# A change to a kernel

A Trainium2 kernel in raw Bass. Each change is traced through the code before it is run; then its result is given, and at the end why.

## The inputs

The reference program's inputs, by name, type and shape:

~~~text
x: float32 [8, 112, 256]
ctx_512: float32 [8, 375, 128]
L0_attn_Wih_q: float32 [1024, 256]
L0_attn_Whh_q: float32 [1024, 256]
L0_attn_b_q: float32 [1024]
L0_attn_Wih_k: float32 [1024, 256]
L0_attn_Whh_k: float32 [1024, 256]
L0_attn_b_k: float32 [1024]
L0_attn_Wq1: float32 [64, 256]
L0_attn_bq1: float32 [64]
L0_attn_Wq2: float32 [1024, 64]
L0_attn_bq2: float32 [1024]
L0_attn_Wk1: float32 [64, 256]
L0_attn_bk1: float32 [64]
L0_attn_Wk2: float32 [256, 64]
L0_attn_bk2: float32 [256]
L0_attn_Wv: float32 [256, 256]
L0_attn_bv: float32 [256]
L0_attn_Wo: float32 [256, 1024]
L0_xattn_Wq: float32 [256, 256]
L0_xattn_bq: float32 [256]
L0_xattn_Wk: float32 [128, 256]
L0_xattn_bk: float32 [256]
L0_xattn_Wv: float32 [128, 256]
L0_xattn_bv: float32 [256]
L0_ffn_w_gate: int32 [768, 256]
L0_ffn_w_up: int32 [768, 256]
L0_ffn_w_down: int32 [256, 768]
L1_attn_Wq: float32 [256, 256]
L1_attn_bq: float32 [256]
L1_attn_Wk: float32 [256, 256]
L1_attn_bk: float32 [256]
L1_attn_Wv: float32 [256, 256]
L1_attn_bv: float32 [256]
L1_attn_Wo: float32 [256, 256]
L1_attn_bo: float32 [256]
L1_xattn_Wq: float32 [256, 256]
L1_xattn_bq: float32 [256]
L1_xattn_Wk: float32 [128, 256]
L1_xattn_bk: float32 [256]
L1_xattn_Wv: float32 [128, 256]
L1_xattn_bv: float32 [256]
L1_xattn_Wo: float32 [256, 256]
L1_xattn_bo: float32 [256]
L1_ffn_gate_w: float32 [9, 256]
L1_ffn_dyn_gate_w: float32 [8, 128, 256]
L1_ffn_dyn_up_w: float32 [8, 128, 256]
L1_ffn_dyn_down_w: float32 [8, 256, 128]
L1_ffn_sh_gate_w: float32 [1, 512, 256]
L1_ffn_sh_up_w: float32 [1, 512, 256]
L1_ffn_sh_down_w: float32 [1, 256, 512]
L2_attn_Wq: float32 [256, 1024]
L2_attn_Wk: float32 [256, 512]
L2_attn_Wv: float32 [256, 512]
L2_attn_Wo: float32 [1024, 256]
L2_xattn_ln1_g: float32 [256]
L2_xattn_ln1_b: float32 [256]
L2_xattn_ln2_g: float32 [256]
L2_xattn_ln2_b: float32 [256]
L2_xattn_a1_wq: float32 [16, 256, 32]
L2_xattn_a1_wk: float32 [16, 256, 32]
L2_xattn_a1_wv: float32 [16, 256, 32]
L2_xattn_a1_li1_w: float32 [512, 256]
L2_xattn_a1_li1_b: float32 [256]
L2_xattn_a1_lnx_g: float32 [256]
L2_xattn_a1_lnx_b: float32 [256]
L2_xattn_a1_lny_g: float32 [256]
L2_xattn_a1_lny_b: float32 [256]
L2_xattn_a1_ln3_g: float32 [256]
L2_xattn_a1_ln3_b: float32 [256]
L2_xattn_a1_li2_w: float32 [256, 1024]
L2_xattn_a1_li2_b: float32 [1024]
L2_xattn_a1_li3_w: float32 [1024, 256]
L2_xattn_a1_li3_b: float32 [256]
L2_xattn_a2_wq: float32 [16, 256, 32]
L2_xattn_a2_wk: float32 [16, 128, 32]
L2_xattn_a2_wv: float32 [16, 128, 32]
L2_xattn_a2_li1_w: float32 [512, 256]
L2_xattn_a2_li1_b: float32 [256]
L2_xattn_a2_lnx_g: float32 [256]
L2_xattn_a2_lnx_b: float32 [256]
L2_xattn_a2_lny_g: float32 [128]
L2_xattn_a2_lny_b: float32 [128]
L2_xattn_a2_ln3_g: float32 [256]
L2_xattn_a2_ln3_b: float32 [256]
L2_xattn_a2_li2_w: float32 [256, 1024]
L2_xattn_a2_li2_b: float32 [1024]
L2_xattn_a2_li3_w: float32 [1024, 256]
L2_xattn_a2_li3_b: float32 [256]
L2_ffn_w1_w: float32 [1024, 256]
L2_ffn_w1_s: float32 [1024]
L2_ffn_w2_w: float32 [1024, 256]
L2_ffn_w2_s: float32 [1024]
L2_ffn_h1_w: float32 [1024, 1024]
L2_ffn_h1_s: float32 [1024]
L2_ffn_h2_w: float32 [1024, 1024]
L2_ffn_h2_s: float32 [1024]
L2_ffn_w3_w: float32 [256, 1024]
L2_ffn_w3_s: float32 [256]
L3_attn_Wp: float32 [256, 40]
L3_attn_bp: float32 [40]
L3_attn_Wv: float32 [256, 256]
L3_attn_Wo: float32 [256, 256]
L3_xattn_Wq: float32 [256, 256]
L3_xattn_Wkv: float32 [512, 128]
L3_xattn_Wo: float32 [256, 256]
L3_ffn_gate_w: float32 [1024, 256]
L3_ffn_up_w: float32 [1024, 256]
L3_ffn_down_w: float32 [256, 1024]
L3_ffn_s_in: float32 [1]
L3_ffn_s_in_down: float32 [1]
~~~

## The kernel

This version passes the check below. Parts that the changes do not touch are left out, as marked.

~~~python
import numpy as np
import concourse.bass as bass
import concourse.mybir as mybir
from concourse.alu_op_type import AluOpType as ALU
F32 = mybir.dt.float32
BF16 = mybir.dt.bfloat16
I32 = mybir.dt.int32
ACT = mybir.ActivationFunctionType
AX = mybir.AxisListType.X
P = 128
B, S, D = 8, 112, 256
T = B * S
KD = D // P
CK, CD = 375, 128
CC = 3
CR = CK // CC
# ... lines 17 to 20 left out
CHUNKS = [(c * CR, CR) for c in range(CC)]
class Signal:
    def __init__(self, nc, stack, name, step=1):
        self.sem = stack.enter_context(nc.semaphore(name))
        self.step, self.sent, self.base = step, 0, 0
    def up(self):
        self.sent += self.step
        return self.sem, self.step
    def __call__(self, n):
        return self.sem, self.base + n * self.step
    def now(self):
        return self.sem, self.sent
    def count(self):
        return (self.sent - self.base) // self.step
class Signals:
    def __init__(self, nc, stack):
        self.every = []
        def new(name):
            self.every.append(Signal(nc, stack, name))
            return self.every[-1]
        self.stage_done = new("stage_done")
        self.vstep = new("vstep")
        self.gstep = new("gstep")
        self.astep = new("astep")
        self.stat_ready = new("stat_ready")
        self.rstd_ready = new("rstd_ready")
        self.xn_ready = new("xn_ready")
        self.xT_full = new("xT_full")
        self.xT_ready = new("xT_ready")
        self.q_full = new("q_full")
        self.q_ready = new("q_ready")
        self.qm_ready = new("qm_ready")
        self.k_full = new("k_full")
        self.k_ready = new("k_ready")
# ... lines 55 to 60 stand in the diff
        self.divided = new("divided")
        self.pt_full = new("pt_full")
        self.pt_ready = new("pt_ready")
        self.pt_v = new("pt_v")
        self.pt_a = new("pt_a")
        self.val_full = new("val_full")
        self.own_ready = new("own_ready")
        self.o_ready = new("o_ready")
        self.oT_full = new("oT_full")
        self.oT_ready = new("oT_ready")
# ... lines 71 to 128 left out
        self.zeroed = new("zeroed")
# ... lines 130 to 147 left out
        self.mem, self.start, self.at, self.end = mem, start, start, start + words
    def take(self, *dims, dt=F32, parts=P):
        n = int(np.prod(dims))
        words = n if dt in (F32, I32) else (n + 1) // 2
        a = self.mem[0:parts, self.at:self.at + words]
        self.at += words
        assert self.at <= self.end, (self.at, self.end)
        if dt is not F32:
            a = a.bitcast(dt)
        names = "abcde"[:len(dims)]
        if len(dims) > 1:
            a = a.rearrange(f"p ({' '.join(names)}) -> p {' '.join(names)}",
                            **{c: d for c, d in zip(names, dims)})
        return a
# ... lines 162 to 165 left out
    def take(*dims, dt=F32, parts=P):
        n = int(np.prod(dims))
        n = n if dt is not BF16 else (n + 1) // 2
        for r in regions:
            if r.at + n <= r.end:
                return r.take(*dims, dt=dt, parts=parts)
        raise AssertionError(("no room for", dims))
    return take
class Core:
    def __init__(self, nc, stack, ins, layouts, out):
        self.nc, self.stack, self.ins, self.layouts, self.out = nc, stack, ins, layouts, out
# ... lines 177 to 179 left out
        mem = stack.enter_context(nc.sbuf_tensor("memory", [P, words], F32))
        ps = stack.enter_context(nc.psum_tensor("banks", [P, 8, 512], F32))
        self.mem, self.banks = mem, ps
        self.bank = lambda n, parts=P, cols=512: ps[0:parts, n, 0:cols]
# ... lines 184 to 190 left out
        self.A = Region(mem, whole.at, 22528)
# ... lines 192 to 194 left out
        self.ahead, self.ahead_stats = whole.take(D, parts=S), whole.take(16, parts=S)
# ... lines 196 to 199 left out
        self.stats = self.small.take(16, parts=S)
# ... lines 201 to 205 left out
        self.bank_free = {}
        self.at = {}
        self.ring, self.ring_at = (), 0
    def load(self, pack, region):
# ... lines 210 to 216 left out
        self.nc.sync.dma_start(dst if dt is F32 else dst.bitcast(dt), self.ins[pack]).then_inc(*landed.up())
        return arrays
    def fill(self, n, read):
        if n in self.bank_free:
            self.nc.tensor.wait_ge(*self.bank_free[n])
        self.bank_free[n] = read
    def next_bank(self, key, read):
        n = self.ring[self.ring_at % len(self.ring)]
        self.ring_at += 1
        self.fill(n, read)
        self.at[key] = n
        return n
    def project(self, out, weights, acts):
        n = len(weights)
        for i in range(n):
            ins = self.nc.tensor.matmul(out, weights[i], acts[i], start=i == 0, stop=i == n - 1)
        return ins
    def tp(self, out, in_):
        n = in_.shape[0]
        return self.nc.tensor.transpose(out, in_, self.ident[0:n, 0:n])
# ... lines 237 to 260 left out
    SP, PE, A, V, G = nc.sync, nc.tensor, nc.scalar, nc.vector, nc.gpsimd
# ... lines 262 to 266 left out
    k.ident, k.causal, k.upper, k.spread = c["ident"], c["causal"], c["upper"], c["spread"]
    k.rows16, k.rows32, k.rows64 = c["rows16"], c["rows32"], c["rows64"]
    k.prefix, k.ones, k.turn8 = c["prefix"], c["ones"], c["turn8"]
# ... lines 270 to 280 left out
    nc, s, V, st = k.nc, k.s, k.nc.vector, k.stats4
# ... lines 282 to 295 left out
def norm_half_turned(k, xT, before, first=0):
    s, V = k.s, k.nc.vector
# ... lines 298 to 310 left out
    s, G = k.s, k.nc.gpsimd
# ... lines 312 to 314 left out
        ins = G.tensor_tensor(k.ahead, k.ahead, rows[0:S, n, :], op)
# ... lines 316 to 319 left out
    rows, cols = (P, CK) if name == "ctxT" else (CR, CC * P)
    k.nc.sync.dma_start(k.first_ctx[0:rows, 0:cols], k.ins[name][0]).then_inc(*k.first_landed.up())
def norm_half_pool(k, before):
    s, G, st = k.s, k.nc.gpsimd, k.stats4
# ... lines 324 to 326 left out
def norm_half_pe(k, xn, before, first=0):
    s, PE = k.s, k.nc.tensor
# ... lines 329 to 337 left out
class Attention:
    H, nk, hd = 16, S, 16
    mask = keepT = None
# ... lines 341 to 344 left out
    prologue, epilogue = (), ()
    out_tiles = KD
    key_step, v_bias, bo = 1, True, False
    ahead = 0
# ... lines 349 to 352 left out
        self.G = self.H // self.Q
# ... lines 354 to 360 left out
        self.ring = (3,) if self.wide and self.H > 1 else (1, 2, 3) if self.wide else (2, 3)
# ... lines 362 to 365 left out
        rows = Region(k.mem, k.small.at, 96)
        self.bufs = bufs
        for u in bufs:
            u["nmax"], u["total"], u["inv"] = (rows.take(16, parts=S) for _ in range(3))
    def order(self):
        for kind, i in self.prologue:
# ... lines 372 to 391 left out
        for kind, i in self.epilogue:
# ... lines 393 to 403 left out
        s, PE = self.s, self.nc.tensor
# ... lines 405 to 424 left out
    def pe(self):
        k, s, PE = self.k, self.s, self.nc.tensor
        H, Q, G, C, nk, hd = self.H, self.Q, self.G, self.C, self.nk, self.hd
        k.ring, k.ring_at = self.ring, 0
        self.pe_begin()
        for step, b, i in self.order():
            u = self.bufs[b % 2]
            if step == "scores":
# ... lines 433 to 442 left out
                pairs = self.score(u, n)
# ... lines 444 to 529 left out
    def pe_more(self, step, b, i, u):
        pass
    def wait_keys(self, b):
        self.nc.tensor.wait_ge(*self.s.xT_ready(b + 1))
    def key_source(self):
        return [self.xT[:, j, :] for j in range(KD)]
    def act(self):
        k, s, A = self.k, self.s, self.nc.scalar
        H, Q, G, C, nk = self.H, self.Q, self.G, self.C, self.nk
        self.act_begin()
        for step, b, i in self.order():
            u = self.bufs[b % 2]
            if step == "scores" and self.wide:
# ... lines 543 to 546 left out
                A.activation(self.P_both[gi % 2][:, n % Q, :], k.bank((b * H + n) % 3, S, nk), ACT.Exp,
                             bias=u["nmax"][:, n:n + 1], scale=1.0,
# ... lines 549 to 581 left out
    def act_more(self, step, b, i, u):
        pass
    def dve(self):
        k, s, nc, V = self.k, self.s, self.nc, self.nc.vector
        H, Q, G, C, nk, hd = self.H, self.Q, self.G, self.C, self.nk, self.hd
        self.dve_begin()
        for step, b, i in self.order():
# ... lines 589 to 668 left out
                V.tensor_copy(self.oT[:, t0:t0 + n, :], k.bank(k.at["oT", b, i], P, n * S).rearrange(
                    "p (t s) -> p t s", t=n)).then_inc(*s.oT_ready.up())
# ... lines 671 to 692 left out
    def dve_more(self, step, b, i, u):
        pass
    def dve_query(self, b, u, ps):
        s, V = self.s, self.nc.vector
# ... lines 697 to 706 left out
        s, V = self.s, self.nc.vector
# ... lines 708 to 712 left out
        s, V, x = self.s, self.nc.vector, self.k.x[:, b, :]
# ... lines 714 to 720 left out
        s, V, st = self.s, self.nc.vector, self.k.stats
# ... lines 722 to 728 left out
        s, V, st = self.s, self.nc.vector, self.k.stats
# ... lines 730 to 734 left out
        k, s, G = self.k, self.s, self.nc.gpsimd
        self.pool_begin()
        norms = 0
        for step, b, i in self.order():
# ... lines 739 to 754 left out
    def pool_more(self, step, b, i, u):
        pass
# ... lines 757 to 759 left out
    second = ()
    def __init__(self, k):
        super().__init__(k)
        self.ring = (4, 5, 7)
# ... lines 764 to 768 left out
    def take_tiled(self, take, bufs):
        self.take_common(take, bufs)
        self.R, self.inv = take(self.tiles, S), take(self.H * self.hd, parts=S)
    def order(self):
        groups = [(b, g) for b in range(B) for g in range(4)]
        for kind, i in self.prologue:
# ... lines 775 to 778 left out
        for kind, i, b in self.second:
            yield kind, b, i
        for at, (b, g) in enumerate(groups):
# ... lines 782 to 802 left out
        for kind, i in self.epilogue:
            yield kind, B - 1, i
    def slot(self, u, g, r):
        rows = slice(32 * r, 32 * r + 32)
# ... lines 807 to 810 left out
        k, s, PE = self.k, self.s, self.nc.tensor
# ... lines 812 to 866 left out
        gi, n = 4 * b + i, self.head(i, r)
# ... lines 868 to 871 left out
        k, s, A = self.k, self.s, self.nc.scalar
# ... lines 873 to 895 left out
                   k.bank(k.at["inverse", b], P, self.tiles * S)).then_inc(*s.r_ready.up())
# ... lines 897 to 899 left out
        k, s, V = self.k, self.s, self.nc.vector
# ... lines 901 to 933 left out
    def pool_more(self, step, b, i, u):
        s, G = self.s, self.nc.gpsimd
        if step == "parity":
            for u in self.bufs:
                G.memset(u["v"], 0.0).then_inc(*s.zeroed.up())
        elif step == "share":
            G.wait_ge(*s.share_ready(b + 1))
            if b:
                G.wait_ge(*s.r_full(b))
            G.tensor_copy(self.inv.rearrange("p (n d) -> p n d", n=16),
                          u["inv"].unsqueeze(2).broadcast_to([S, 16, self.hd])).then_inc(*s.inv_ready.up())
        else:
            super().pool_more(step, b, i, u)
    def take_parity(self, take):
        self.parity = take(2)
        self.q_bias = take(2, KD) if "bq" in self.w else None
    def dve_parity(self):
        k, s, V = self.k, self.s, self.nc.vector
        V.tensor_reduce(self.parity, k.rows16.rearrange("p (r m) -> p m r", m=2), AX, ALU.add).then_inc(*s.vstep.up())
        V.wait_ge(*s.vstep.now())
        V.tensor_scalar(self.parity, self.parity, self.scale, None, ALU.mult).then_inc(*s.vstep.up())
        V.wait_ge(*s.vstep.now())
        if self.q_bias is not None:
            for m in range(2):
                ins = V.tensor_scalar(self.q_bias[:, m, :], self.w["bq"], self.parity[:, m:m + 1], None, ALU.mult)
            ins.then_inc(*s.vstep.up())
            V.wait_ge(*s.vstep.now())
    def dve_query(self, b, u, ps):
        s, V = self.s, self.nc.vector
# ... lines 963 to 973 left out
        s, V = self.s, self.nc.vector
        if not self.par:
            return super().dve_value(u, i, rows, bk)
        of = lambda a, m: a.rearrange("p (n m d) -> p n m d", m=2, d=16)[:, :, m, :]
# ... lines 978 to 985 left out
        s, V = self.s, self.nc.vector
# ... lines 987 to 1001 left out
        self.ring = (6, 7)
# ... lines 1003 to 1005 left out
        rows = Region(k.mem, k.small.at, 96)
        self.bufs = bufs
        for u in bufs:
            u["nmax"], u["total"], u["inv"] = (rows.take(16, parts=S) for _ in range(3))
        self.R, self.inv = take(self.tiles, S), take(self.H * self.hd, parts=S)
# ... lines 1011 to 1016 left out
        for kind, i, b in self.second:
# ... lines 1018 to 1034 left out
        for kind, i in self.tail:
# ... lines 1036 to 1039 left out
        k, s, PE = self.k, self.s, self.nc.tensor
# ... lines 1041 to 1078 left out
        k, s, A = self.k, self.s, self.nc.scalar
# ... lines 1080 to 1099 left out
        k, s, V = self.k, self.s, self.nc.vector
# ... lines 1101 to 1116 left out
                          k.bank(k.at["inverse", b], P, self.tiles * S)).then_inc(*s.r_ready.up())
# ... lines 1118 to 1125 left out
    def pool_more(self, step, b, i, u):
        s, G = self.s, self.nc.gpsimd
        if step == "weights" and self.keep is not None:
            G.wait_ge(*s.exp_done(16 * b + 4 * i + 4))
            G.tensor_tensor(self.P_all[:, i], self.P_all[:, i], self.keep[0:S, :].unsqueeze(1).broadcast_to([S, 4, S]),
                            ALU.mult).then_inc(*s.masked.up())
        else:
            super().pool_more(step, b, i, u)
# ... lines 1134 to 1140 left out
        self.bias = k.load("l0a_bias", k.biases)
# ... lines 1142 to 1149 left out
        self.xn = wk.take(HALF, D, parts=S)
# ... lines 1151 to 1158 left out
        at = lambda first, n: flat[:, first - 3 * n * B:first + n * B].rearrange("p (s c) -> p s c", s=4)
# ... lines 1160 to 1167 left out
        k, s, PE, GT, w, whh = self.k, self.s, self.nc.tensor, self.GT, self.w, self.whh
        norm_half_pe(k, self.xn, 0, first=4)
# ... lines 1170 to 1209 left out
        k, s, A = self.k, self.s, self.nc.scalar
# ... lines 1211 to 1240 left out
        src = self.xW[:, l, t, 6 * B:8 * B] if last else self.xW[:, l, t, 0:6 * B]
        self.nc.scalar.copy(self.slots[l][last][:, 3, :], src).then_inc(*self.s.xw_in.up())
    def pool(self):
        k, s, G = self.k, self.s, self.nc.gpsimd
# ... lines 1245 to 1266 left out
        k, s, V, GT = self.k, self.s, self.nc.vector, self.GT
# ... lines 1268 to 1315 left out
class Causal(Attention):
# ... lines 1317 to 1326 left out
    def pe(self):
# ... lines 1328 to 1330 left out
        for step, b, i in self.order():
            n = self.units * b + i
            if step == "sc":
# ... lines 1334 to 1336 left out
                for j in range(4):
                    for h in range(2):
                        q, kT = self.score(b, i, h, j)
# ... lines 1340 to 1355 left out
    def act(self):
        k, s, A = self.k, self.s, self.nc.scalar
        for step, b, i in self.order():
            n = self.units * b + i
            if step == "exp":
                for h in range(2):
# ... lines 1362 to 1364 left out
                    for j in range(4):
                        at, weights = 4 * h + j, self.P[n % 2][:, h, j, :]
                        A.activation(weights, weights, ACT.Exp,
                                     bias=self.nmax[n % 2][:, at:at + 1], scale=1.0,
# ... lines 1369 to 1371 left out
    def dve(self):
        k, s, V = self.k, self.s, self.nc.vector
        self.dve_begin()
        for step, b, i in self.order():
            n = self.units * b + i
            if step == "max":
# ... lines 1378 to 1384 left out
                for h in range(2):
                    V.wait_ge(*s.masked(2 * n + h + 1))
                    V.tensor_reduce(self.nmax[n % 2][:, 4 * h:4 * h + 4], self.P[n % 2][:, h], AX, ALU.max,
                                    negate=True).then_inc(*s.nmax_ready.up())
# ... lines 1389 to 1414 left out
    def pool_more(self, step, b, i):
        pass
class L0Attn(Causal):
# ... lines 1418 to 1431 left out
    def order(self):
        for c in range(-1, B + 3):
            for step, i, lag in self.EVEN + self.ODD:
                if 0 <= c - lag < B:
                    yield step, c - lag, i
# ... lines 1437 to 1439 left out
    def score(self, b, i, h, j):
        rows = slice(64 * h, 64 * h + 64)
        return self.q[b % 2][rows, 4 * i + j, :], self.kT[b % 2][rows, 2 * i + j // 2, :]
    def pe_more(self, step, b, i):
# ... lines 1444 to 1479 left out
    def act_more(self, step, b, i):
        k, s, A = self.k, self.s, self.nc.scalar
        if step == "values":
            n = 2 * b + i
            A.wait_ge(*s.val_full(n + 1))
            if b >= 2:
                A.wait_ge(*s.y_full(b - 1))
            A.copy(self.oT[b % 2][:, 4 * i:4 * i + 4, :].rearrange("p t s -> p (t s)"),
                   k.bank(6 + n % 2, P, 4 * S)).then_inc(*s.oT_ready.up())
# ... lines 1489 to 1492 left out
    def dve_more(self, step, b, i):
# ... lines 1494 to 1527 left out
class CrossL0(Attention):
# ... lines 1529 to 1544 left out
    def order(self):
        for n in range(B + 3):
            for step, lag in self.SLOT:
                last = {"fT": HALF, "fstats": HALF, "convert": 3}
                if 0 <= n - lag < last.get(step, B):
                    yield step, n - lag
# ... lines 1551 to 1561 left out
    def pe(self):
# ... lines 1563 to 1565 left out
        for step, b in self.order():
# ... lines 1567 to 1579 left out
            elif step == "keys":
                PE.wait_ge(*k.ctx(b + 1))
                for t in range(KD):
                    bank = k.next_bank(("keys", b, t), s.k_ready(KD * b + t + 1))
                    PE.matmul(k.bank(bank, P, CK), w["wk"][:, 0, t * P:(t + 1) * P], ctx, start=True,
                              stop=True).then_inc(*s.k_full.up())
# ... lines 1586 to 1600 left out
            elif step == "sc":
                PE.wait_ge(*s.q_ready(b + 1))
                PE.wait_ge(*s.k_ready(KD * (b + 1)))
                k.fill(b % 2, s.exp_done(b + 1))
                k.project(k.bank(b % 2, S, CK), [self.q[b % 2][:, j, :] for j in range(KD)],
                          [self.kT[b % 2][:, j, :] for j in range(KD)]).then_inc(*s.sc_full.up())
            elif step == "turn":
                PE.wait_ge(*s.exp_done(b + 1))
# ... lines 1609 to 1612 left out
            elif step == "values":
                PE.wait_ge(*s.pt_ready(b + 1))
                PE.wait_ge(*s.v_ready(2 * (b + 1)))
                k.fill(6 + b % 2, s.y_read(b + 1))
                k.project(k.bank(6 + b % 2, S, D), [self.PT[0:CR, c, :] for c in range(CC)],
                          [self.v[b % 3][0:CR, c, :] for c in range(CC)]).then_inc(*s.val_full.up())
    def act(self):
        k, s, A = self.k, self.s, self.nc.scalar
        A.wait_ge(*k.landed["l0x"].now())
        for step, b in self.order():
# ... lines 1623 to 1632 left out
            elif step == "convert":
                A.wait_ge(*k.landed["l0f"].now())
                A.activation(*self.conversions[b], ACT.Copy, scale=1.0 / 127.0)
            elif step == "keys":
                if b >= 2:
                    A.wait_ge(*s.sc_full(b - 1))
                for t in range(KD):
                    A.wait_ge(*s.k_full(KD * b + t + 1))
                    A.activation(self.kT[b % 2][:, t, :], k.bank(k.at["keys", b, t], P, CK), ACT.Identity,
                                 bias=self.w["bk"][:, t:t + 1], scale=1.0).then_inc(*s.k_ready.up())
            elif step == "sc":
                A.wait_ge(*s.nmax_ready(b + 1))
# ... lines 1645 to 1647 left out
                A.activation(self.P[b % 2], k.bank(b % 2, S, CK), ACT.Exp, bias=self.nmax[b % 2], scale=1.0,
                             accum_out=self.total[b % 2]).then_inc(*s.exp_done.up())
    def dve(self):
        k, s, V, w = self.k, self.s, self.nc.vector, self.w
        V.wait_ge(*k.landed["l0x"].now())
        for step, b in self.order():
            if step == "stats":
# ... lines 1655 to 1670 left out
            elif step == "q":
                V.wait_ge(*s.q_full(b + 1))
                if b >= 2:
                    V.wait_ge(*s.sc_full(b - 1))
                V.tensor_tensor(self.q[b % 2], k.bank(k.at["q", b], P, KD * S).rearrange("p (t s) -> p t s", t=KD),
                                w["bq"].unsqueeze(2).broadcast_to([P, KD, S]), ALU.add).then_inc(*s.q_ready.up())
            elif step == "v":
                if b >= 3:
                    V.wait_ge(*s.val_full(b - 2))
                for part, n in enumerate((2, 1)):
                    V.wait_ge(*s.v_full(2 * b + part + 1))
                    V.tensor_tensor(self.v[b % 3][0:CR, 2 * part:2 * part + n, :],
                                    k.bank(k.at["v", b, part], CR, n * D).rearrange("p (c d) -> p c d", c=n),
                                    w["bv"][0:CR, :].unsqueeze(1).broadcast_to([CR, n, D]),
                                    ALU.add).then_inc(*s.v_ready.up())
            elif step == "sc":
                V.wait_ge(*s.sc_full(b + 1))
                V.tensor_reduce(self.nmax[b % 2], k.bank(b % 2, S, CK), AX, ALU.max,
                                negate=True).then_inc(*s.nmax_ready.up())
            elif step == "inv":
                V.wait_ge(*s.exp_done(b + 1))
                V.reciprocal(self.inv[b % 2], self.total[b % 2]).then_inc(*s.inv_ready.up())
            elif step == "turn":
                V.wait_ge(*s.pt_full(b + 1))
                if b:
                    V.wait_ge(*s.val_full(b))
                V.tensor_copy(self.PT[0:CR].rearrange("p c s -> p (c s)"),
                              k.bank(k.at["turn", b], CR, CC * S)).then_inc(*s.pt_ready.up())
            elif step == "add":
                x = k.x[:, b, :]
                V.wait_ge(*s.val_full(b + 1))
# ... lines 1702 to 1704 left out
    def pool(self):
        k, s, G = self.k, self.s, self.nc.gpsimd
        for step, b in self.order():
            if step == "stats":
                G.wait_ge(*s.stat_ready(b + 1))
                G.tensor_tensor(k.stats[:, 9:10], k.stats[:, 8:9], k.minus_half[0:S, :],
                                ALU.pow).then_inc(*s.rstd_ready.up())
            elif step == "fstats":
                st = self.fst
                G.wait_ge(*s.ctx_stat(b + 1))
                if b:
                    G.wait_ge(*s.fT_full(b))
                G.tensor_tensor(st[:, 9:10], st[:, 8:9], k.minus_half[0:S, :], ALU.pow).then_inc(*s.ctx_rstd.up())
                G.wait_ge(*s.ctx_rstd(b + 1))
                G.tensor_scalar(self.fn, k.x[:, b, :], st[:, 6:7], st[:, 9:10], ALU.subtract,
                                ALU.mult).then_inc(*s.fn_ready.up())
# ... lines 1721 to 1744 stand in the diff
            if b > 1:
                SP.wait_ge(*k.ctx(b - 1))
            if b > 2:
                SP.wait_ge(*s.v_ready(CC * (b - 1)))
            SP.dma_start(self.ctx[:, b % 2, :], k.ins["ctxT"][b]).then_inc(*k.ctx.up())
    def pe_begin(self):
        self.nc.tensor.wait_ge(*self.k.landed[self.pack].now())
    def act_begin(self):
        self.nc.scalar.wait_ge(*self.k.landed[self.pack].now())
    def dve_begin(self):
        k, s, V = self.k, self.s, self.nc.vector
        V.wait_ge(*k.landed[self.pack].now())
    def wait_keys(self, b):
        self.batch = b
        self.nc.tensor.wait_ge(*(self.k.ctx(b) if b else self.k.first_landed.now()))
    def key_source(self):
        return [self.ctx[:, self.batch % 2, :] if self.batch else self.k.first_ctx[:, 0:CK]]
class CrossL3(Cross):
    def __init__(self, k):
        super().__init__(k, "l3x")
        self.row_stats = Region(k.mem, k.small.at + 112, 16).take(16, parts=S)
    def order(self):
# ... lines 1767 to 1775 stand in the diff
        if step == "row":
            V.wait_ge(*s.y_read(b + 1))
            if b:
                V.wait_ge(*s.cn_ready(b))
            norm_row_stats(self.k, b, self.row_stats, s.ctx_stat)
        else:
            super().dve_more(step, b, i, u)
    def pool_more(self, step, b, i, u):
        s = self.s
        if step == "row":
            norm_row(self.k, b, self.row_stats, s.ctx_stat(b + 1), s.ctx_rstd).then_inc(*s.cn_ready.up())
        else:
            super().pool_more(step, b, i, u)
class L1Attn(TiledSelf):
    hd = 16
    scale, k_pieces, key_step, share, near, qm = 0.25, 1, 2, 0.6, True, None
    ahead = 1
    prologue = (("xT", 0), ("parity", 0), ("stats", 0, 1), ("k", 0), ("q", 0), ("xn", 0, 1))
    second = (("v", 0, 0), ("xT", 0, 1))
    plan = ((("y", 0, -1), ("k", 0, 1), ("stats", 0, 2)), (("q", 0, 1), ("near", 0, 0)), (("xn", 0, 2),),
            (("v", 0, 1), ("xT", 0, 2)), ())
    tail = (("y", 0),)
    def __init__(self, k):
        super().__init__(k)
# ... lines 1800 to 1802 left out
        self.oT, self.y_sb = take(KD, S), take(D, parts=S)
        self.take_self(take, [dict(q=take(2, KD, S), kT=take(KD, S), v=take(1, 2, D, parts=S), near=take(KD, S))
                              for _ in range(2)])
        self.take_parity(take)
        self.w_q, self.w_k, self.w_v, self.w_out = w["wq"], w["wk"], w["wv"], w["wo"]
        self.k_bias, self.v_bias, self.bo = w["bk"], w["bv"], w["bo"]
# ... lines 1809 to 1816 left out
    def pe_more(self, step, b, i, u):
        k, s, PE = self.k, self.s, self.nc.tensor
        if step == "near":
            PE.wait_ge(*s.v_ready(b + 1))
            bank = k.next_bank(("near", b), s.near_ready(b + 1))
            for t in range(KD):
                for m in range(2):
                    ins = PE.matmul(k.bank(bank, P, KD * S)[:, t * S:(t + 1) * S], u["v"][:, 0, m, t * P:(t + 1) * P],
                                    k.spread[0:S, :], start=m == 0, stop=m == 1)
            ins.then_inc(*s.near_full.up())
        else:
            super().pe_more(step, b, i, u)
    def act_more(self, step, b, i, u):
        k, s, A = self.k, self.s, self.nc.scalar
        if step == "near":
            A.wait_ge(*s.near_full(b + 1))
            A.copy(u["near"].rearrange("p t s -> p (t s)"),
                   k.bank(k.at["near", b], P, KD * S)).then_inc(*s.near_ready.up())
        else:
            super().act_more(step, b, i, u)
    def pool_more(self, step, b, i, u):
        s, G = self.s, self.nc.gpsimd
        if step == "norm":
            G.wait_ge(*s.near_ready(b + 1))
            G.wait_ge(*s.o_ready(b + 1))
            G.tensor_tensor(self.oT, self.oT, u["near"], ALU.add).then_inc(*s.oT_ready.up())
        else:
            super().pool_more(step, b, i, u)
class L2Attn(Causal):
    KV = 4
    SLOT = (("y", 0, 4), ("turn", 0, 3), ("sc", 0, 2), ("max", 0, 2), ("stats", 0, 0), ("exp", 0, 2), ("rot", 0, 1),
            ("values", 0, 3), ("rot", 1, 1), ("xn", 0, 0), ("rot", 2, 1), ("v", 0, 1), ("xT", 0, 0), ("inv", 0, 2))
    def __init__(self, k):
        super().__init__(k)
# ... lines 1851 to 1854 left out
        self.q, self.kT = [take(8, S) for _ in range(2)], [take(self.KV, S) for _ in range(2)]
        self.v, self.oT = [take(self.KV * P, parts=S) for _ in range(3)], [take(8, S)] * 2
# ... lines 1857 to 1860 left out
    def order(self):
        for n in range(B + 4):
            for step, i, lag in self.SLOT:
                if (step in ("stats", "xn")) <= n - lag < B:
                    yield step, n - lag, i
            if n in (6, 7, 10, 11):
                yield "ahead", 0, (6, 7, 10, 11).index(n)
# ... lines 1868 to 1873 left out
    def score(self, b, i, h, j):
        n = 4 * h + j
        return self.q[b % 2][:, n, :], self.kT[b % 2][:, n // 2, :]
    def turned(self, b, i):
        q, kT = self.q[b % 2], self.kT[b % 2]
        return (q[:, 0:4], q[:, 4:8], kT)[i], (1, 0, 1)[i]
    def pe_more(self, step, b, i):
# ... lines 1881 to 1904 left out
        elif step == "values":
            PE.wait_ge(*s.v_ready(b + 1))
            for h in range(2):
# ... lines 1908 to 1913 left out
                ins.then_inc(*s.val_full.up())
    def act_more(self, step, b, i):
        k, s, A = self.k, self.s, self.nc.scalar
        if step == "turn":
            for h in range(2):
                A.wait_ge(*s.pt_full(2 * b + h + 1))
                if b:
                    A.wait_ge(*s.val_full(2 * (b - 1) + h + 1))
                self.copy_turned(A.copy, b, h).then_inc(*s.pt_ready.up())
        elif step == "values":
            for h in range(2):
                A.wait_ge(*s.val_full(2 * b + h + 1))
                if b:
                    A.wait_ge(*s.y_full(b))
                A.copy(self.oT[b % 2][:, 4 * h:4 * h + 4, :].rearrange("p t s -> p (t s)"),
                       k.bank(6 + h, P, 4 * S)).then_inc(*s.oT_ready.up())
        elif step == "v":
            A.wait_ge(*s.v_full(b + 1))
            if b >= 3:
                A.wait_ge(*s.val_full(2 * (b - 2)))
            A.copy(self.v[b % 3], k.bank(k.at["v", b], S, self.KV * P)).then_inc(*s.v_ready.up())
# ... lines 1935 to 1940 left out
    def dve_more(self, step, b, i):
# ... lines 1942 to 1969 left out
    def pool_more(self, step, b, i):
        k, s, G = self.k, self.s, self.nc.gpsimd
        if step == "ahead" and i == 3:
            ahead_block_rows(k)
        elif step == "ahead" and i == 1:
            G.wait_ge(*k.landed["l2x_rows"].now())
            G.wait_ge(*s.xT_full(1))
            ahead_block_pool(k, k.x[:, 0, :], k.packs["l2x_rows"]["rows"], 0)
        elif step == "stats":
            G.wait_ge(*s.stat_ready(b))
            G.tensor_tensor(k.stats[:, 9:10], k.stats[:, 8:9], k.minus_half[0:S, :],
                            ALU.pow).then_inc(*s.rstd_ready.up())
        elif step == "rot":
            dst, slot = self.turned(b, i)
            G.wait_ge(*s.q_ready(3 * b + i + 1))
            G.tensor_tensor(dst, dst, self.tmp[:, slot], ALU.add).then_inc(*s.rot_ready.up())
class L2Block(Attention):
    H, hd = 16, 32
    scale, qm = float(np.float32(32) ** np.float32(-0.5)), None
    out_tiles = 4
    ahead = 1
    q_bias = k_bias = v_bias = None
# ... lines 1992 to 2005 left out
    def pe_more(self, step, b, i, u):
        k, s, PE = self.k, self.s, self.nc.tensor
        if step == "xT3":
            PE.wait_ge(*s.x3_ready(b + 1))
            bank = k.next_bank(("xT3", b), s.x3T_ready(b + 1))
            for t in range(KD):
                ins = k.tp(k.bank(bank, P, KD * S)[:, t * S:(t + 1) * S], self.xl[:, t * P:(t + 1) * P])
            ins.then_inc(*s.x3T_full.up())
        else:
            super().pe_more(step, b, i, u)
# ... lines 2016 to 2034 left out
    def dve_more(self, step, b, i, u):
# ... lines 2036 to 2052 left out
    def act_more(self, step, b, i, u):
        k, s, A = self.k, self.s, self.nc.scalar
        if step == "v" and i in self.v_by_act:
            rows, F = self.chunks[i][1], self.w_v.shape[2]
            A.wait_ge(*s.v_full(self.C * b + i + 1))
            A.copy(u["v"][0:rows, i, :], k.bank(k.at["v", b, i], rows, F)).then_inc(*s.v_ready.up())
        else:
            super().act_more(step, b, i, u)
# ... lines 2061 to 2063 left out
    def pool_more(self, step, b, i, u):
        s, G = self.s, self.nc.gpsimd
        if step == "xm":
            xm = self.base(b)
            if b:
                G.wait_ge(*s.xl_ready(b))
                G.tensor_tensor(xm, xm, self.row(self.ln), ALU.mult).then_inc(*s.gstep.up())
                G.wait_ge(*s.gstep.now())
                G.tensor_tensor(xm, xm, self.row(self.ln + 1), ALU.add).then_inc(*s.xm_ready.up())
                G.wait_ge(*s.xm_ready(b))
            G.tensor_tensor(self.shifted[b % 3], xm, self.row(self.lib), ALU.add).then_inc(*s.sh_ready.up())
        elif step == "y":
            G.wait_ge(*s.y_read(b + 1))
            G.tensor_tensor(self.k.acc[:, b, :], self.xo, self.base(b), ALU.add).then_inc(*s.x_ready.up())
        else:
            super().pool_more(step, b, i, u)
class L2Block1(L2Block, TiledSelf):
    k_pieces, key_step, v_by_act = 1, 4, (0,)
    lib, ln, ln3 = 4, 0, 8
    prologue = (("ln", 0, 1), ("xT", 0), ("xm", 0), ("xm", 0, 1), ("k", 0), ("q", 0), ("stats", 0, 1), ("xn", 0, 1))
    second = (("v", 0, 0), ("xT", 0, 1))
    plan = ((("k", 0, 1), ("xn3", 0, -1), ("ln", 0, 2)), (("q", 0, 1), ("xm", 0, 2)),
# ... lines 2086 to 2104 left out
    def key_source(self):
        return [self.yT[:, j, :] for j in range(KD)]
# ... lines 2107 to 2109 left out
class L2Block2(L2Block, Tiled):
    k_pieces, v_by_act = 4, (0, 1, 2)
    lib, ln, ln3 = 6, 2, 16
    prologue = (("cstat", 0), ("cn", 0), ("xm", 0), ("xT", 0), ("q", 0), ("cT", 0), ("k", 0), ("k", 1))
    second = (("k", 2, 0), ("v", 0, 0), ("v", 1, 0), ("ln", 0, 1), ("xm", 0, 1), ("stats", 0, 1), ("xn", 0, 1))
    plan = ((("inverse", 0, -1), ("xT", 0, 1), ("cstat", 0, 1), ("v", 2, 0), ("cn", 0, 1)),
# ... lines 2116 to 2118 left out
    epilogue = (("y", 0), ("stats3", 0), ("xn3", 0), ("xT3", 0))
# ... lines 2120 to 2143 left out
    def wait_keys(self, b):
        self.nc.tensor.wait_ge(*self.s.cT_ready(b + 1))
    def key_source(self):
        return [self.cT]
    def pe_more(self, step, b, i, u):
        k, s, PE = self.k, self.s, self.nc.tensor
        if step == "cT":
            PE.wait_ge(*s.cn_ready(b + 1))
            bank = k.next_bank(("cT", b), s.cT_ready(b + 1))
            for c in range(CC):
                ins = k.tp(k.bank(bank, P, CK)[:, c * CR:(c + 1) * CR], self.cn[0:CR, c, :])
            ins.then_inc(*s.cT_full.up())
        else:
            super().pe_more(step, b, i, u)
    def dve_more(self, step, b, i, u):
# ... lines 2159 to 2177 left out
    def pool_more(self, step, b, i, u):
# ... lines 2179 to 2193 left out
class L3Attn(Attention):
    SLOT = (("y", 5), ("values", 4), ("divide", 4), ("scores", 3), ("stats", 0), ("feats", 2), ("mask", 3), ("paths", 1),
            ("xn", 0), ("v", 1), ("features", 1), ("xT", 0))
    H, F = 8, 2 ** DEPTH
# ... lines 2198 to 2211 left out
    def order(self):
        for n in range(B + 5):
            for step, lag in self.SLOT:
                if (step in ("stats", "xn")) <= n - lag < B:
                    yield step, n - lag
# ... lines 2217 to 2373 left out
class Gated:
    HALF_BANKS = (0, 2, 4)
# ... lines 2376 to 2490 left out
class L1Ffn:
    E, TOP, CAP, SH = 8, 4, 140, 4
    def __init__(self, k):
# ... lines 2494 to 2496 left out
        E, R = self.E, self.TOP
# ... lines 2498 to 2962 left out
    def bank(self, n, name):
        it = self.tiles[name]
        return self.k.banks[:, 6 + n % 2, :].bitcast(BF16)[:, 0:it * P].rearrange("p (n r) -> p n r", n=it)
# ... lines 2966 to 2983 left out
class L3Ffn:
    HID = 1024
    UNITS = (("rows", 0), ("rows", 1)) + tuple(("hidden", b) for b in range(B))
# ... lines 2987 to 3380 left out
~~~

## The check

Each version is built for the chip and then run in the instruction-level simulator with its race detector on. The run must end, and the outputs must be finite and agree with the reference within bounds. A version can fail by a data race, a semaphore race, a deadlock, NaN or inf, wrong values, a read of memory that it has not written, or a refusal by the build. The simulator fills memory that was never written with NaN and refuses most reads of bytes that still belong to an earlier tile. The race detector takes semaphore waits and drains, with what follows from them, as order. Queue order serves between TensorE's matmuls and transposes, except in the row-tile case below; on another engine it does not order a compute instruction's write after an earlier compute instruction's read, whatever the distance. It also counts as data races, when nothing orders them, two engines on one PSUM bank and 32-partition quadrant, reads included; two matmuls from different row tiles of one tiling mode into one bank and quadrant; and two Pool instructions in which different Q7 cores both read or both write the same 16 partitions, the cores being counted from each operand's start partition. A wait on an engine's compute instruction covers its earlier compute instructions. Most reads of SBUF or PSUM bytes last written under another tensor's name are refused, padding included.

## Change 1, to the kernel above

~~~diff
--- before.py
+++ after.py
@@ -55,6 +55,11 @@
         self.v_full = new("v_full")
         self.v_ready = new("v_ready")
         self.sc_full = new("sc_full")
+        self.masks_ready = new("masks_ready")
+        self.peak_full = new("peak_full")
+        self.peak_ready = new("peak_ready")
+        self.turned_full = new("turned_full")
+        self.esum_ready = new("esum_ready")
         self.masked = new("masked")
         self.nmax_ready = new("nmax_ready")
         self.exp_done = new("exp_done")
@@ -1721,24 +1726,223 @@
 class Cross(Tiled):
     hd = 16
     scale, k_pieces, qm = 0.25, KD, None
-    prologue = (("stats", 0), ("xn", 0), ("k", 0), ("xT", 0), ("parity", 0), ("q", 0))
-    second = (("k", 1, 0), ("stats", 0, 1), ("vv", 0, 0), ("v", 2, 0), ("xn", 0, 1))
-    plan = ((("inverse", 0, -1), ("xT", 0, 1)),
-            (("q", 0, 1), ("k", 0, 1)),
-            (("y", 0, -1), ("k", 1, 1), ("stats", 0, 2)),
-            (("vv", 0, 1), ("v", 2, 1), ("xn", 0, 2)))
+    pairs = 8 * B
+    prologue = (("parity", 0), ("stats", 0), ("xn", 0), ("kk", 0), ("xT", 0), ("q", 0))
+    second = (("kk", 1, 0), ("stats", 0, 1), ("vv", 0, 0), ("v", 2, 0), ("xn", 0, 1))
+    plan = ((("xT", 0, 1), ("stats", 0, 2)), (), (("q", 0, 1),), (("kk", 0, 1), ("xn", 0, 2), ("y", 0, -1)), (), (),
+            (("vv", 0, 1),), (("v", 2, 1), ("kk", 1, 1)))
     epilogue = (("y", 0),)
     def __init__(self, k, pack):
         super().__init__(k)
-        self.pack = pack
+        self.pack, self.ring = pack, (7,)
         w = self.w = k.packs[pack]
         take = buffers(k.work, k.extra, k.extra_b)
         self.xn, self.xT, self.ctx = take(D, parts=S), take(KD, S), take(2, CK)
         self.oT, self.y_sb = take(KD, S), take(D, parts=S)
-        self.take_tiled(take, [dict(q=take(2, KD, S), kT=take(KD, CK), v=take(CC, 2, D)) for _ in range(2)])
+        self.bufs = [dict(q=take(2, KD, S), kT=take(KD, 2, CK), v=take(CC, 2, D)) for _ in range(2)]
+        self.eT = [take(4, CC * S) for _ in range(3)]
+        self.esum = [take(4, S) for _ in range(3)]
+        self.peaks = take(4, P, parts=S)
+        self.R = take(KD * S)
         self.w_q, self.w_k, self.w_v, self.w_out = w["wq"], w["wk"], w["wv"], w["wo"]
         self.k_bias, self.v_bias, self.bo = w.get("bk"), w.get("bv"), w.get("bo")
         self.take_parity(take)
+        self.mask, self.one, self.k_shift = take(2), take(2), take(2, KD)
+        self.ones = take(2, 32)
+    def pair(self, n):
+        b, i = divmod(n, 8)
+        t, j = divmod(i, 4)
+        return b, t, j % 2, j // 2, 2 * (n % 3)
+    def order(self):
+        for kind, i in self.prologue:
+            yield kind, 0, i
+        yield "score", 0, 0
+        yield "score", 0, 1
+        for kind, i, b in self.second:
+            yield kind, b, i
+        yield "peak", 0, 0
+        for n in range(self.pairs):
+            b, i = divmod(n, 8)
+            if n + 1 < self.pairs:
+                yield "peak", (n + 1) // 8, n + 1
+            yield "cross", b, n
+            if n >= 4 and n % 4 < 2:
+                yield "weighted", (n - 4) // 8, (n - 4) // 4 * 2 + n % 4
+            if b and i == 1:
+                yield "norm", b - 1, 0
+            for kind, at, ahead in self.plan[i]:
+                if 0 <= b + ahead < B:
+                    yield kind, b + ahead, at
+        yield "weighted", B - 1, 4 * B - 2
+        yield "weighted", B - 1, 4 * B - 1
+        yield "norm", B - 1, 0
+        for kind, i in self.epilogue:
+            yield kind, B - 1, i
+    def score(self, n, r):
+        b, t, m, h, x = self.pair(n)
+        u, rows = self.bufs[b % 2], slice(64 * h + 32 * r, 64 * h + 32 * r + 32)
+        return self.nc.tensor.matmul(self.k.bank(x + r, S, CK), u["q"][rows, m, t, :], u["kT"][rows, t, m, :],
+                                     start=True, stop=True)
+    def turned_score(self, n, c, r):
+        b, t, m, h, x = self.pair(n)
+        u, rows = self.bufs[b % 2], slice(64 * h + 32 * r, 64 * h + 32 * r + 32)
+        return self.nc.tensor.matmul(self.k.banks[0:CR, x + r, c * S:(c + 1) * S],
+                                     u["kT"][rows, t, m, c * CR:(c + 1) * CR], u["q"][rows, m, t, :],
+                                     start=True, stop=True)
+    def pe_score_waits(self, n):
+        k, s, PE = self.k, self.s, self.nc.tensor
+        b, t, m, h, x = self.pair(n)
+        if n % 8 == 0:
+            PE.wait_ge(*s.q_ready(b + 1))
+        if n % 4 == 0:
+            PE.wait_ge(*s.k_ready(KD * b + t + 1))
+        k.fill(x, s.exp_done(n + 1))
+        k.bank_free[x + 1] = s.exp_done(n + 1)
+    def pe_more(self, step, b, i, u):
+        k, s, PE = self.k, self.s, self.nc.tensor
+        if step == "kk":
+            self.wait_keys(b)
+            src, w = self.key_source(), self.w_k
+            bank = k.next_bank(("k", b, i), s.k_ready(KD * b + i + 1))
+            k.project(k.bank(bank, P, CK), [w[:, j, i * P:(i + 1) * P] for j in range(len(src))],
+                      src).then_inc(*s.k_full.up())
+        elif step == "score":
+            self.pe_score_waits(i)
+            self.score(i, 0)
+            self.score(i, 1).then_inc(*s.sc_full.up())
+        elif step == "peak":
+            b, t, m, h, x = self.pair(i)
+            PE.wait_ge(*s.nmax_ready(i + 1))
+            k.tp(k.banks[:, x, 384:384 + S], self.peaks[:, 2 * m + h, :]).then_inc(*s.peak_full.up())
+        elif step == "cross":
+            n, more = i, i + 2 < self.pairs
+            if more:
+                self.pe_score_waits(n + 2)
+            PE.wait_ge(*s.peak_ready(n + 1))
+            for r in range(2):
+                if more:
+                    ins = self.score(n + 2, r)
+                    if r:
+                        ins.then_inc(*s.sc_full.up())
+                self.turned_score(n, r, 0)
+                self.turned_score(n, r, 1)
+            self.turned_score(n, 2, 0)
+            self.turned_score(n, 2, 1).then_inc(*s.turned_full.up())
+        elif step == "weighted":
+            g, eT = i % 4, self.eT[i % 3]
+            t, m = divmod(g, 2)
+            if g == 0:
+                PE.wait_ge(*s.v_ready(CC * (b + 1)))
+                if b == 0:
+                    PE.wait_ge(*s.zeroed(3))
+                k.fill(6, s.oT_ready(b + 1))
+            PE.wait_ge(*s.esum_ready(8 * b + 4 * t + m + 3))
+            for c in range(CC):
+                for r in range(4):
+                    PE.matmul(k.banks[32 * r:32 * r + 32, 6, t * S:(t + 1) * S],
+                              u["v"][0:CR, c, m, 128 * t + 32 * r:128 * t + 32 * r + 32],
+                              eT[0:CR, r, c * S:(c + 1) * S], start=g == 0 and c == 0, stop=c == CC - 1 and m == 1,
+                              skip_group_check=True)
+            for r in range(4):
+                ins = PE.matmul(k.banks[32 * r:32 * r + 32, 6, (KD + t) * S:(KD + t + 1) * S], self.ones[0:CR, m, :],
+                                self.esum[i % 3][0:CR, r, :], start=False, stop=m == 1, skip_group_check=True)
+            ins.then_inc(*s.val_full.up())
+        else:
+            super().pe_more(step, b, i, u)
+    def act_more(self, step, b, i, u):
+        k, s, A = self.k, self.s, self.nc.scalar
+        if step == "kk":
+            if b == 0 and i == 0:
+                A.wait_ge(*s.masks_ready(1))
+            A.wait_ge(*s.k_full(KD * b + i + 1))
+            bk = k.bank(k.at["k", b, i], P, CK)
+            for m in range(2):
+                ins = A.activation(u["kT"][:, i, m, :], bk, ACT.Identity, bias=self.k_shift[:, m, i:i + 1],
+                                   scale=self.mask[:, m:m + 1])
+            ins.then_inc(*s.k_ready.up())
+        elif step == "cross":
+            b, t, m, h, x = self.pair(i)
+            gi = 4 * b + 2 * t + m
+            A.wait_ge(*s.turned_full(i + 1))
+            if gi >= 3:
+                A.wait_ge(*s.val_full(gi - 2))
+            A.activation(self.eT[gi % 3][0:CR, 2 * h:2 * h + 2, :], k.banks[0:CR, x:x + 2, 0:CC * S],
+                         ACT.Exp).then_inc(*s.exp_done.up())
+    def dve_peaks(self, n):
+        s, V = self.s, self.nc.vector
+        b, t, m, h, x = self.pair(n)
+        if n == 0:
+            V.wait_ge(*s.zeroed(3))
+        at = 64 * h + 16 * (1 - m)
+        V.wait_ge(*s.sc_full(n + 1))
+        V.tensor_reduce(self.peaks[:, 2 * m + h, at:at + 33:32], self.k.banks[0:S, x:x + 2, 0:CK], AX, ALU.max,
+                        negate=True).then_inc(*s.nmax_ready.up())
+    def dve_more(self, step, b, i, u):
+        k, s, V = self.k, self.s, self.nc.vector
+        if step == "score":
+            self.dve_peaks(i)
+        elif step == "cross":
+            if i + 2 < self.pairs:
+                self.dve_peaks(i + 2)
+        elif step == "peak":
+            b, t, m, h, x = self.pair(i)
+            rows = slice(64 * h, 64 * h + 64)
+            q = self.bufs[b % 2]["q"][rows, m, t, :]
+            V.wait_ge(*s.peak_full(i + 1))
+            V.tensor_tensor(q, k.banks[rows, x, 384:384 + S], q, ALU.add).then_inc(*s.peak_ready.up())
+        elif step == "norm":
+            V.wait_ge(*s.val_full(4 * (b + 1)))
+            V.reciprocal(self.R, k.banks[:, 6, KD * S:2 * KD * S]).then_inc(*s.vstep.up())
+            V.wait_ge(*s.vstep.now())
+            V.tensor_tensor(self.oT.rearrange("p t s -> p (t s)"), k.bank(6, P, KD * S), self.R,
+                            ALU.mult).then_inc(*s.oT_ready.up())
+        elif step == "kk":
+            pass
+        elif step == "weighted":
+            pass
+        else:
+            super().dve_more(step, b, i, u)
+    def dve_parity(self):
+        k, s, V = self.k, self.s, self.nc.vector
+        V.tensor_reduce(self.mask, k.rows16.rearrange("p (r m) -> p m r", m=2), AX, ALU.add).then_inc(*s.vstep.up())
+        for m in range(2):
+            V.tensor_reduce(self.one[:, m:m + 1], k.ident[:, 16 * (1 - m)::32], AX, ALU.add).then_inc(*s.vstep.up())
+        V.wait_ge(*s.vstep.now())
+        V.tensor_scalar(self.parity, self.mask, self.scale, None, ALU.mult).then_inc(*s.vstep.up())
+        for m in range(2):
+            if self.k_bias is not None:
+                ins = V.tensor_scalar(self.k_shift[:, m, :], self.k_bias, self.mask[:, m:m + 1], self.one[:, m:m + 1],
+                                      ALU.mult, ALU.add)
+            else:
+                ins = V.tensor_copy(self.k_shift[:, m, :], self.one[:, m:m + 1].broadcast_to([P, KD]))
+        ins.then_inc(*s.masks_ready.up())
+        V.wait_ge(*s.vstep.now())
+        if self.q_bias is not None:
+            for m in range(2):
+                ins = V.tensor_scalar(self.q_bias[:, m, :], self.w["bq"], self.parity[:, m:m + 1], None, ALU.mult)
+            ins.then_inc(*s.vstep.up())
+            V.wait_ge(*s.vstep.now())
+    def pool_more(self, step, b, i, u):
+        s, G = self.s, self.nc.gpsimd
+        if step == "parity":
+            for u in self.bufs:
+                G.memset(u["v"], 0.0).then_inc(*s.zeroed.up())
+            G.memset(self.ones, 0.0).then_inc(*s.gstep.up())
+            G.memset(self.peaks, 0.0).then_inc(*s.gstep.up())
+            G.wait_ge(*s.gstep.now())
+            for m in range(2):
+                ins = G.memset(self.ones[:, m, 16 * m:16 * m + 16], 1.0)
+            ins.then_inc(*s.zeroed.up())
+        elif step == "cross":
+            b, t, m, h, x = self.pair(i)
+            gi = 4 * b + 2 * t + m
+            eT, esum = self.eT[gi % 3][0:CR, 2 * h:2 * h + 2, :], self.esum[gi % 3][0:CR, 2 * h:2 * h + 2, :]
+            G.wait_ge(*s.exp_done(i + 1))
+            if gi >= 3:
+                G.wait_ge(*s.val_full(gi - 2))
+            G.tensor_tensor(esum, eT[:, :, 0:S], eT[:, :, S:2 * S], ALU.add).then_inc(*s.gstep.up())
+            G.wait_ge(*s.gstep.now())
+            G.tensor_tensor(esum, esum, eT[:, :, 2 * S:3 * S], ALU.add).then_inc(*s.esum_ready.up())
     def sp(self):
         k, s, SP = self.k, self.s, self.nc.sync
         for b in range(1, B):
@@ -1767,9 +1971,9 @@
         for step in super().order():
             yield step
             kind, b, i = step
-            if kind == "turn4" and b > 1 and i == (1, 2):
+            if kind == "cross" and b > 1 and i % 8 == 5:
                 yield "row", b - 2, 0
-            if kind == "values4" and (b, i) == (B - 1, 2):
+            if kind == "weighted" and i == 4 * B - 2:
                 yield "row", B - 2, 0
     def dve_more(self, step, b, i, u):
         s, V = self.s, self.nc.vector
~~~

### Trace

1. The diff, hunk by hunk.
 - Signals: five new semaphores, `masks_ready`, `peak_full`, `peak_ready`, `turned_full`, `esum_ready`.
 - `Cross` header: new prologue, `second` and an eight-entry `plan`; `pairs = 64`; ring `(7,)`.
 - `Cross.__init__`: `take_tiled` gone; `kT` is now `take(KD, 2, CK)`; new `eT`, `esum`, `peaks`, `R`, `mask`, `one`, `k_shift`, `ones`.
 - New `pair` and `order`: score banks x, x+1 with x in 0, 2, 4.
 - PE: `kk`, `score`, `peak`, `cross`, `weighted` (bank 6).
 - ACT: `kk`, and the exp in `cross`.
 - DVE: peaks, adding the peak into q, `norm`, masks.
 - Pool: memsets and `esum`.
 - `sp` is context and unchanged: it loads `ctx[:, b % 2, :]`.
 - `CrossL3.order`: `row` hooks on `cross` and `weighted`.

2. Pairs. `divmod(n, 8)`, then t, m, h: n=0 gives (0,0,0,0, x=0), n=1 m=1 x=2, n=2 h=1 x=4, n=3 m=1 h=1 x=0, n=63 b=7 t=1 m=1 h=1 x=0. Could score 3 overwrite banks 0 and 1 while they are in use? In `cross` 1, `pe_score_waits(3)` calls `k.fill(0, ...)`, which waits on `exp_done(1)`. That exp reads both banks `x:x+2`, so the one wait covers bank 1 as well. On first use banks 1, 3 and 5 skip their earlier `bank_free` entry. The stage hand-over that would decide this is left out.

3. Within one pair, bank x. Scores raise `sc_full`; the DVE reduces both banks and raises `nmax_ready(n+1)`; PE waits on it and transposes `peaks` into columns 384:496; the DVE waits `peak_full`, reads, and raises `peak_ready`; PE waits before the turned scores in columns 0:336. Each change of engine is ordered. Row tiles: r=0 goes to bank x and r=1 to bank x+1. The full-height transpose is separated by waits on both sides. Closed.

4. Does the added peak hit the right q row? `at = 64*h + 16*(1-m)` with step 32 lands in rows of the other parity, where q[m] is zero through `parity`. `one[:, m]` sums `ident[:, 16*(1-m)::32]`, so it is 1 on exactly those partitions, and kT holds 1 there. The turned score therefore equals score minus max. The first score meets q = 0 there, so it is unaffected. The remaining columns of `peaks` are zero, from the memset behind `zeroed(3)`. Slot reuse is at n+4, after DVE peak n has waited on `peak_full(n+1)`. This holds.

5. `eT` and `esum`, three deep. Group gi = 4b+2t+m: pairs 0,2 are group 0; pairs 1,3 group 1; pairs 4,6 group 2; pairs 5,7 group 3. Pair 5 reuses slot 0 and waits `val_full(1)`. PE issues `weighted` 0 right after `cross` 4, and it needs `esum_ready(3)`, that is pair 2. Middle: pair 8 (gi 4) waits `val_full(2)`, issued after `cross` 5. End: groups 30 and 31 follow the loop. Pool separates its two adds by a `gstep` wait. No cycle appears.

6. Bank 6. Is `start` at g=0, c=0 enough for the `(KD+t)` columns? The Trainium skill's PSUM page says the first matmul clears the bits of the whole 2 KiB bank on the quadrants written, and later unflagged matmuls overwrite where the bit is clear. All four quadrants get one at c=0, before any denominator. `norm` b-1 comes at n=8b+1 and `weighted` g=0 of b at n=8b+4, with a fill waiting `oT_ready(b)`. Operands fit: Pool touches only SBUF, and outputs start at partitions 0/32/64/96.

7. The ctx buffer. `sp` runs b = 1..7; DMA b writes slot b % 2, waiting `k.ctx(b - 1)` (the previous load landed) and, for b > 2, `s.v_ready(CC * (b - 1))`. At b=3 it overwrites slot 1, which holds batch 1, after `k.ctx(2)` and `v_ready(6)`. Who still reads batch 1's ctx at that time? The readers are `kk` 0, `kk` 1, `vv` and `v` 2 of batch 1.

8. Their new order for batch 1, from `plan` with b=0: i=3 gives `kk 0`, i=6 gives `vv 0`, i=7 gives `("v", 2, 1), ("kk", 1, 1)`. So `kk 1` comes after the last value chunk. In the old plan `("k", 1, 1)` stood in the third entry and `v 2` in the fourth, so the last `v_ready` covered every ctx read. Batch 0 is also safe: it uses `first_ctx`, and `second` has `kk 1` first.

9. Does something else hold DMA 3 back until `kk 1`? `v_ready(6)` is the evacuation of `v 2` of batch 1, three increments per batch, as PE's `v_ready(CC * (b + 1))` also counts. PE's `kk 1` runs `next_bank` on ring `(7,)`, so it follows the read of the bank's previous user, `v 2`: its matmul starts only after `v_ready(6)` or later. The DMA is released by that same count. `k.ctx(2)` is a load completion and says nothing about PE. `k_ready(4)`, which would cover the read, is not among SP's waits. So the matmul reading `self.ctx[:, 1, :]` and the DMA writing it are unordered in both directions.

10. Is it timing-dependent? The DMA could only follow `kk 1` if a wait said so, and none does. The same pair recurs for b=4..7, with batch b-2. The DMA can land first as well, which would give wrong keys, but the missing order itself is what a race detector reports. The skill's DMA page gives the completion semaphore as the ordering an author has for DMAs; no semaphore of the reader is waited on here.

11. Remaining places. Space: `kT` doubled and `eT` takes 4032 words, against a removed `take_tiled` whose body is left out, so no total can be formed. `Cross.act_more` drops the parent's other steps; that parent body is left out, so whether `vv` was there cannot be read. `row` in `CrossL3` at i%8 == 5 follows `y` of b-1, issued at i=3, so its `y_read` wait for b-2 is met.

12. Weighing. The hole of steps 7 to 9 exists on every schedule and is built from printed lines, the left-out value steps apart. Build refusals and a dropped step rest on unseen lines and are weaker. The forecast is a data race on `ctx`, between SP's load of batch 3 and the PE key projection `kk 1` of batch 1.

Verdict before the run: it fails with a data race (chance of passing: 5 in 100).

### Result

The version failed with a data race.

~~~text
RaceCondition: Single-core race (core 0)
READ(memory) without proper synchronization with prior op WRITE(memory) that updates ctx_landed to 176, but this READ only waited on ctx_landed >= 144. The prior op is SDMA packets on HWDGE queue of SP (qSPDynamicHW) engines 0,1,2,3,4,5,6,7,8,9,10,11,12,13,14,15 (#24 on engine 0).
Prior Instruction I-24950 :  SP DMACopy wait:S[v_ready]>=38 out=[dt.float32@memory_set+47155:[[53100, 128], [1, 375]]] in=[dt.float32@in_ctxT_set+144000:[[375, 128], [1, 375]]] queue=qSPDynamicHW mode=Copy oob_is_err=True cce_op=AluOpType.bypass single_packet=False ant_dge_precooked=True  update:S[ctx_landed]+=16
Current Instruction I-22493 :  PE Matmult wait:S[v_ready]>=38 out=[dt.float32@banks_set+3584:[[4096, 128], [1, 375]]] in=[dt.float32@memory_set+47155:[[53100, 128], [1, 375]], dt.float32@memory_set+8140:[[53100, 128], [1, 128]]] start_tensor_calc=True stop_tensor_calc=True tile_size=(128, 128) tile_position=(0, 0)  update:S[k_full]++1
  Fil
~~~

## Trying a fix

Steps 7 to 9 found this. The write is SP's load from `in_ctxT` offset 144000, three batches of 48000, so batch 3. The PE matmul waiting on `ctx_landed >= 144` is batch 1's `kk 1`. Both wait on `v_ready >= 38`. The last `v_ready` has to cover `kk 1` again.

~~~diff
--- before.py
+++ after.py
@@ -1731,5 +1731,5 @@
     second = (("kk", 1, 0), ("stats", 0, 1), ("vv", 0, 0), ("v", 2, 0), ("xn", 0, 1))
     plan = ((("xT", 0, 1), ("stats", 0, 2)), (), (("q", 0, 1),), (("kk", 0, 1), ("xn", 0, 2), ("y", 0, -1)), (), (),
-            (("vv", 0, 1),), (("v", 2, 1), ("kk", 1, 1)))
+            (("vv", 0, 1),), (("kk", 1, 1), ("v", 2, 1)))
     epilogue = (("y", 0),)
     def __init__(self, k, pack):
~~~

With `kk 1` before `v 2` in the last `plan` entry, PE issues both key projections and `vv` ahead of the last value matmul. The `v_ready` that SP awaits follows that matmul, so every read of the ctx slot is covered, as in the old plan. Ring `(7,)` now makes `v 2` wait for `k_ready`; ACT raises it after an exp whose `turned_full` PE has already issued, so no cycle appears. The left-out value steps and space totals remain the risk. Chance of passing: 83 in 100.

The patched version passed the check.

The run confirms that the swap removes the race for all reloads through `sp`; the patched version was not run on a chip. It cures the fault: `kk` 1 now reads before the last value chunk. The reload's overlap with `kk` 1, which it removes, was the fault itself; on bank 7, `v` 2 now waits for the read of `kk` 1, where `kk` 1 waited for the read of `v` 2. "The last `v_ready` has to cover `kk 1`" is too strong, since an added `k_ready(KD * (b - 1))` wait in `sp` would order them too.

## Why change 1 failed

The deciding rule comes from the checker and the message: a semaphore wait or a drain, or what follows from one, must order the two accesses, which are a DMA's write and a PE read. A count that releases both the reader and the reload orders neither against the other. Before the change, both key projections stood ahead of the last value chunk in `plan`, so the count that SP awaits came after the last read of the slot.

A chip could be harmed too: the Trainium skill's overview calls unsynchronised access to the same memory a real hazard, and batch 3's ctx could enter batch 1's keys. How often it would strike is not run.

The trace in hindsight. Steps 7 to 9 decided it, and they hold. Recounted: `k_ready(4)` is 2·1+1+1; the `eT` total is 3·4·336 = 4032 words; pair 5 is group 3 in slot 0 and waits `val_full(1)`; pair 63 has x=0. Step 11 is wrong in one detail: the body of `take_tiled` is printed, and it is `take_common`, which it calls, that is left out, so the space total still cannot be formed. Step 2's hand-over, and step 11's space total and the other steps of `act_more`, rested on left-out lines. The patched version keeps all of them unchanged, so none fails the check. The runs showed no second fault.

To carry over. When a change reorders steps that read a reused buffer, check that what releases the reload still comes after every read of the buffer, be it a count from the last reader or one that follows it. A reader released by that same count can run beside the reload unless something else orders the two.
